# A change to a kernel

A Trainium2 kernel in Tile for eight cores. Each change is traced through the code before it is run; then its result is given, and at the end why.

## The inputs

From the reference program:

~~~python
kernel_name = 'mk_metaformer_d1_conv_nchw128_r2_fd9990'
~~~

The reference program's inputs, by name, type and shape, before any split over the cores:

~~~text
x: bfloat16 [16, 64, 36, 100]
L0_conv_w_d: bfloat16 [64, 64, 1, 9]
L0_conv_w_u: bfloat16 [64, 64, 1, 9]
L0_conv_w_r: bfloat16 [64, 64, 9, 1]
L0_conv_w_l: bfloat16 [64, 64, 9, 1]
L0_ffn_router_w: bfloat16 [64, 8]
L0_ffn_router_b: bfloat16 [8]
L0_ffn_expert_w: bfloat16 [8, 64, 64]
L0_ffn_expert_b: bfloat16 [8, 64]
~~~

## The kernel

This version passes the check below.

~~~python
from concourse import mybir
from concourse.kernels.custom_comms.mesh import tile_mesh_allgather_device
BF = mybir.dt.bfloat16
F32 = mybir.dt.float32
ALU = mybir.AluOpType
ACTF = mybir.ActivationFunctionType
AX = mybir.AxisListType
ENG = mybir.EngineType
H, W, C = 36, 100, 64
HP = H // 2
WP = W // 2
E = 8
GROUPS = [(w, w + 7) for w in range(93, 8, -7)] + [(4, 9), (0, 4)]
GN = 7 * HP
def input_shard_spec():
    return {"x": (("core_a", "core_b", "hbm"), None, None, None)}
def kernel(tc, ins, outs):
    nc = tc.nc
    with tc.tile_pool(name="const", bufs=1) as cp, \
            tc.tile_pool(name="work", bufs=2) as wk, \
            tc.tile_pool(name="ffn", bufs=6) as fp, \
            tc.psum_pool(name="ps", bufs=1) as pp:
        K = Kernel(tc, nc, ins, outs[0], cp, wk, fp, pp)
        with tc.manual_schedule(engines={ENG.PE, ENG.DVE, ENG.Activation, ENG.Pool}):
            K.prolog()
            K.vertical()
            K.right()
            K.left()
        K.gather()
class Task:
    def __init__(self, eng, cost, fn, deps):
        self.eng, self.cost, self.fn, self.deps = eng, cost, fn, [d for d in deps if d is not None]
        self.slot = None
class Kernel:
    def __init__(self, tc, nc, ins, out, cp, wk, fp, pp):
        self.tc, self.nc, self.ins, self.out = tc, nc, ins, out
        self.cp, self.wk, self.fp, self.pp = cp, wk, fp, pp
    def const(self, name, shape, dt=BF):
        return self.cp.tile(shape, dt, name=name)
    def bank(self, i, shape, dt=F32):
        return self.pp.tile(shape, dt, name=f"bank{i}", tag=f"bank{i}")
    def prolog(self):
        nc, ins, const = self.nc, self.ins, self.const
        x = ins["x"]
        self.XN = XN = const("XN", [128, H, W])
        xn_src = x.rearrange("b c h w -> (b c) h w")
        self.wn = {n: const("wn_" + n, [128, C * 9]) for n in "durl"}
        wsrc = {n: ins["L0_conv_w_" + n].rearrange("o i a b -> o (i a b)") for n in "durl"}
        nc.scalar.dma_start(out=self.wn["d"][0:64], in_=wsrc["d"])
        nc.sync.dma_start(out=XN[:, 0:2], in_=xn_src[:, 0:2])
        nc.sync.dma_start(out=self.wn["d"][64:128], in_=wsrc["d"])
        for h0, h1 in ((2, 6), (6, 16), (16, 36)):
            nc.sync.dma_start(out=XN[:, h0:h1], in_=xn_src[:, h0:h1])
        for n in "url":
            for q in range(2):
                nc.sync.dma_start(out=self.wn[n][q * 64:q * 64 + 64], in_=wsrc[n])
        self.XC = XC = const("XC", [128, 2, HP, W])
        for b in range(2):
            v = x[b].rearrange("c (i q) w -> q c i w", q=2)
            for q in range(2):
                nc.sync.dma_start(out=XC[q * 64:q * 64 + 64, b], in_=v[q])
        self.eps6 = const("eps6", [128, 1], F32)
        nc.vector.memset(self.eps6[:], 1e-6)
        self.eps5 = const("eps5", [128, 1], F32)
        nc.vector.memset(self.eps5[:], 1e-5)
        nc.scalar.preload_act_table_set("natural_log_exp_and_others")
        self.ident = ident = const("ident", [128, 128])
        nc.gpsimd.memset(ident[:], 0.0)
        nc.gpsimd.affine_select(out=ident[:], in_=ident[:], compare_op=ALU.not_equal, fill=1.0,
                                base=0, pattern=[[-1, 128]], channel_multiplier=1)
        self.T = {}
        for n in "durl":
            self.T[n] = const("T_" + n, [128, 10, C])
            nc.gpsimd.memset(self.T[n][0:64, 9], 0.0)
            nc.gpsimd.memset(self.T[n][64:128, 0], 0.0)
        self.Jm = Jm = const("Jm", [128, 128])
        nc.vector.memset(Jm[:], 0.0)
        nc.vector.memset(Jm[0:64, 0:64], 1.0 / 64)
        nc.vector.memset(Jm[64:128, 64:128], 1.0 / 64)
        self.Pm = Pm = const("Pm", [128, 2, 2, 128])
        nc.vector.memset(Pm[:], 0.0)
        self.Cm = Cm = const("Cm", [128, 128])
        nc.vector.tensor_tensor(out=Cm[:], in0=ident[:], in1=Jm[:], op=ALU.subtract)
        for b in range(2):
            s = slice(b * 64, b * 64 + 64)
            for p in range(2):
                nc.vector.tensor_copy(out=Pm[s, b, p, p * 64:p * 64 + 64], in_=Cm[s, s])
        self.RB = RB = const("RB", [128, 2, H, WP + 4])
        self.CB = CB = const("CB", [128, 2, W, HP + 4])
        nc.gpsimd.memset(RB[:, :, :, 0:2], 0.0)
        nc.gpsimd.memset(RB[:, :, :, WP + 2:], 0.0)
        self.W5 = {}
        ln = [self.ln_tasks(c) for c in range(H // 2)]
        ln[0][0]()
        ln[0][1]()
        self.permute("d", 0, nc.vector.tensor_copy)
        ln[0][2]()
        self.permute("d", 1, nc.scalar.copy)
        ln[0][3]()
        ln[0][4]()
        pt = self.w_transpose("d")
        ln[0][5]()
        W5 = self.W5["d"]
        nc.vector.tensor_copy(out=W5[:, 0:3], in_=pt[:, 0:3])
        nc.scalar.copy(out=W5[:, 3:5], in_=pt[:, 3:5])
        self.ln = ln
    def permute(self, n, half, cp):
        src = self.wn[n].rearrange("p (i t) -> p t i", t=9)
        s = slice(half * 64, half * 64 + 64)
        cp(out=self.T[n][s, half:9 + half], in_=src[s])
    def w_transpose(self, n, bank=6):
        nc, T = self.nc, self.T[n]
        self.W5[n] = self.const("W5_" + n, [128, 5, 128])
        pt = self.bank(bank, [128, 5, 128], BF)
        for k in range(5):
            nc.tensor.transpose(pt[:, k], T[:, 2 * k:2 * k + 2].rearrange("p a c -> p (a c)"), self.ident[:])
        return pt
    def ln_tasks(self, c):
        nc, wk = self.nc, self.wk
        h0, h1 = 2 * c, 2 * c + 2
        st = {}
        def d():
            st["d"] = self.bank(2 + c % 2, [128, 2, 2, WP])
            for b in range(2):
                for p in range(2):
                    nc.tensor.matmul(st["d"][:, b], lhsT=self.Pm[:, b, p], rhs=self.XN[:, h0:h1, p::2],
                                     start=(p == 0), stop=(p == 1))
        def sq():
            st["sq"] = wk.tile([128, 2, 2, WP], BF, name="lnsq")
            nc.scalar.activation(out=st["sq"][:], in_=st["d"][:], func=ACTF.Square)
        def var():
            st["v"] = self.bank(4 + c % 2, [128, 2, 2, WP])
            nc.tensor.matmul(st["v"][:], lhsT=self.Jm[:], rhs=st["sq"][:], start=True, stop=True)
        def ln():
            st["rs"] = wk.tile([128, 2, 2, WP], F32, name="lnrs")
            nc.scalar.activation(out=st["rs"][:], in_=st["v"][:], func=ACTF.Ln, bias=self.eps6[:])
        def ex():
            nc.scalar.activation(out=st["rs"][:], in_=st["rs"][:], func=ACTF.Exp, scale=-0.5)
        def mul():
            nc.vector.tensor_tensor(out=self.RB[:, :, h0:h1, 2:WP + 2], in0=st["d"][:], in1=st["rs"][:], op=ALU.mult)
        return [d, sq, var, ln, ex, mul]
    def step(self, b, w5, buf, dst, src, n):
        nc = self.nc
        z = self.bank(b, [128, 64])
        for k in range(5):
            nc.tensor.matmul(z[:, 0:n], lhsT=w5[:, k], rhs=buf[:, b, src, k:k + n], start=(k == 0), stop=(k == 4))
        return z
    def update(self, b, z, buf, dst, n):
        self.nc.vector.scalar_tensor_tensor(out=buf[:, b, dst, 2:n + 2], in0=z[:, 0:n], scalar=0.0,
                                            in1=buf[:, b, dst, 2:n + 2], op0=ALU.max, op1=ALU.add)
    def dummy(self, n):
        z = self.bank(7, [128, 512])
        self.nc.tensor.matmul(z[:, 0:n], lhsT=self.ident[:], rhs=self.Pm.rearrange("p a b c -> p (a b c)")[:, 0:n],
                              start=True, stop=True)
    def relayout(self, h, cp):
        q = h % 2
        for p in range(2):
            cp(out=self.CB[q * 64:q * 64 + 64, :, p::2, 2 + h // 2],
               in_=self.RB[p * 64:p * 64 + 64, :, h, 2:WP + 2])
    def vertical(self):
        nc, RB, CB = self.nc, self.RB, self.CB
        todo = {}
        def at(s, f):
            todo.setdefault(s, []).append(f)
        for c in range(1, H // 2):
            s = 2 * c - 6
            for k, f in enumerate(self.ln[c]):
                at(max(0, s + (0, 1, 2, 3, 3, 4)[k]) if c > 2 else 0, f)
        for i, n in enumerate("url"):
            s0 = 8 + 8 * i
            at(s0, lambda n=n: self.permute(n, 0, nc.gpsimd.tensor_copy))
            at(s0, lambda n=n: self.permute(n, 1, nc.gpsimd.tensor_copy))
            def tr(n=n):
                pt = self.w_transpose(n)
                at_next.append((n, pt))
            at(s0 + 5, tr)
            def ev(n=n):
                for m, pt in at_next:
                    if m == n:
                        nc.scalar.copy(out=self.W5[n][:], in_=pt[:])
            at(s0 + 6, ev)
        at_next = []
        at(1, lambda: nc.gpsimd.memset(CB[:, :, :, 0:2], 0.0))
        at(1, lambda: nc.gpsimd.memset(CB[:, :, :, HP + 2:], 0.0))
        first = todo.pop(0, [])
        for f in first:
            f()
        for h in range(1, H):
            for b in range(2):
                z = self.step(b, self.W5["d"], RB, h, h - 1, WP)
                self.update(b, z, RB, h, WP)
            for f in todo.pop(h, []):
                f()
        assert not todo, todo
        self.ffn_consts()
        self.relayout(0, nc.scalar.copy)
        self.relayout(H - 1, nc.scalar.copy)
        for h in range(H - 2, 1, -1):
            for b in range(2):
                z = self.step(b, self.W5["u"], RB, h, h + 1, WP)
                self.update(b, z, RB, h, WP)
                self.dummy(64)
            self.relayout(h, nc.scalar.copy)
        h = 1
        zs = [self.step(b, self.W5["u"], RB, h, h + 1, WP) for b in range(2)]
        for b in range(2):
            for p in range(2):
                s = slice(p * 64, p * 64 + 64)
                nc.vector.scalar_tensor_tensor(out=CB[64:128, b, p::2, 2], in0=zs[b][s, 0:WP], scalar=0.0,
                                               in1=RB[s, b, h, 2:WP + 2], op0=ALU.max, op1=ALU.add)
    def right(self):
        for w in range(1, W):
            for b in range(2):
                z = self.step(b, self.W5["r"], self.CB, w, w - 1, HP)
                self.update(b, z, self.CB, w, HP)
    def ffn_consts(self):
        nc, ins, const = self.nc, self.ins, self.const
        self.J2 = const("J2", [128, 2])
        nc.gpsimd.memset(self.J2[:], 0.0)
        nc.gpsimd.memset(self.J2[0:64, 0:1], 1.0 / 64)
        nc.gpsimd.memset(self.J2[64:128, 1:2], 1.0 / 64)
        self.Rb = const("Rb", [128, 2, E])
        nc.gpsimd.memset(self.Rb[:], 0.0)
        self.We = const("We", [128, E, 2, C])
        nc.gpsimd.memset(self.We[:], 0.0)
        self.Be = const("Be", [128, 2, C])
        nc.gpsimd.memset(self.Be[:], 0.0)
        self.Sel = const("Sel", [128, E, 128])
        nc.gpsimd.memset(self.Sel[:], 0.0)
        nc.gpsimd.affine_select(out=self.Sel[:], in_=self.Sel[:], compare_op=ALU.not_equal, fill=1.0, base=-16,
                                pattern=[[-1, E], [-8, 2], [0, C]], channel_multiplier=1)
        rbb = const("rbb", [128, E])
        nc.sync.dma_start(out=rbb[:], in_=ins["L0_ffn_router_b"][:].partition_broadcast(128))
        for q in range(2):
            s = slice(q * 64, q * 64 + 64)
            nc.sync.dma_start(out=self.Rb[s, q], in_=ins["L0_ffn_router_w"][:])
            nc.sync.dma_start(out=self.We[s, :, q], in_=ins["L0_ffn_expert_w"].rearrange("e d c -> d e c"))
            nc.sync.dma_start(out=self.Be[q * 8:q * 8 + 8, q], in_=ins["L0_ffn_expert_b"][:])
        self.rbias = const("rbias", [128, E], F32)
        for e in range(E):
            nc.gpsimd.tensor_scalar(out=self.rbias[:, e:e + 1], in0=rbb[:, e:e + 1], scalar1=-e * 2.0 ** -19,
                                    scalar2=1.0, op0=ALU.add, op1=ALU.mult)
        self.NG = 4
        self.gate = [const(f"gate{i}", [128, 2, 128]) for i in range(self.NG)]
        for g in self.gate:
            nc.gpsimd.memset(g[:], 0.0)
        self.OUTS = const("OUTS", [128, 2, HP, W])
    def group_tasks(self, gi, prev):
        nc, fp = self.nc, self.fp
        w0, w1 = GROUPS[gi]
        nw = w1 - w0
        n = nw * HP
        N2 = 2 * n
        tasks, S = [], {}
        def pe(c):
            return c / 1.95 + 2.5
        def dve(c):
            return (65 + c) / 0.96
        def act(c, src=61):
            return (src + c) / 1.2
        def add(name, eng, cost, fn, *deps):
            t = Task(eng, cost, fn, [d if isinstance(d, Task) else (S[d] if d in S else prev.get(d)) for d in deps])
            S[name] = t
            tasks.append(t)
            return t
        B = {}
        gate = self.gate[gi % self.NG]
        def f_t():
            B["t"] = fp.tile([128, 2, GN], BF, name="t")
            nc.gpsimd.tensor_tensor(out=B["t"][:, :, 0:n].rearrange("p b (w i) -> p b w i", i=HP),
                                    in0=self.XC[:, :, :, w0:w1].rearrange("p b i w -> p b w i"),
                                    in1=self.CB[:, :, w0:w1, 2:HP + 2], op=ALU.add)
        add("t", "Pool", 800, f_t)
        def f_d():
            B["d"] = self.bank(1, [128, 2, GN])
            nc.tensor.matmul(B["d"][:, :, 0:n], lhsT=self.Cm[:], rhs=B["t"][:, :, 0:n], start=True, stop=True)
        p_sq = prev.get("sq")
        add("d", "PE", pe(N2), f_d, "t", *([p_sq] if p_sq else []))
        def f_db():
            B["db"] = fp.tile([128, 2, GN], BF, name="db")
            nc.scalar.copy(out=B["db"][:, :, 0:n], in_=B["d"][:, :, 0:n])
        add("db", "ACT", act(N2), f_db, "d")
        def f_sq():
            B["sq"] = fp.tile([128, 2, GN], BF, name="sq")
            nc.scalar.activation(out=B["sq"][:, :, 0:n], in_=B["d"][:, :, 0:n], func=ACTF.Square)
        add("sq", "ACT", act(N2), f_sq, "d")
        def f_vl():
            B["vl"] = vl = self.bank(2, [128, 64])
            B["V"] = vl[0:n, 0:4]
            B["L"] = vl[0:n, 4:36].rearrange("p (g e) -> p g e", e=E)
            for b in range(2):
                nc.tensor.matmul(vl[0:n, 4 + 16 * b:20 + 16 * b], lhsT=B["db"][:, b, 0:n],
                                 rhs=self.Rb.rearrange("p q e -> p (q e)"), start=True, stop=True)
                nc.tensor.matmul(vl[0:n, 2 * b:2 * b + 2], lhsT=B["sq"][:, b, 0:n], rhs=self.J2[:],
                                 start=True, stop=True)
        pl = prev.get("l1")
        add("vl", "PE", 4 * 55, f_vl, "db", "sq", *([pl] if pl else []))
        def small(k):
            return fp.tile([128, 4], F32, name=k)
        def wide(k):
            return fp.tile([128, 4, E], F32, name=k)
        def bc(a):
            return a.unsqueeze(2).to_broadcast([n, 4, E])
        def f_lnv():
            B["lv"] = small("lv")
            nc.scalar.activation(out=B["lv"][0:n], in_=B["V"], func=ACTF.Ln, bias=self.eps5[0:n])
        add("lv", "ACT", act(4) + 93, f_lnv, "vl")
        def f_rs():
            B["rs"] = small("rs")
            nc.scalar.activation(out=B["rs"][0:n], in_=B["lv"][0:n], func=ACTF.Exp, scale=-0.5)
        add("rs", "ACT", act(4, 112), f_rs, "lv")
        def f_l1():
            B["l1"] = wide("l1")
            nc.vector.tensor_tensor(out=B["l1"][0:n], in0=B["L"], in1=bc(B["rs"][0:n]), op=ALU.mult)
        add("l1", "DVE", dve(32), f_l1, "rs")
        def f_l2():
            B["l2"] = wide("l2")
            nc.vector.tensor_tensor(out=B["l2"][0:n], in0=B["l1"][0:n],
                                    in1=self.rbias[0:n].unsqueeze(1).to_broadcast([n, 4, E]), op=ALU.add)
        add("l2", "DVE", dve(32), f_l2, "l1")
        def f_m1():
            B["m1"] = small("m1")
            nc.vector.tensor_reduce(out=B["m1"][0:n], in_=B["l2"][0:n], axis=AX.X, op=ALU.max)
        add("m1", "DVE", dve(32), f_m1, "l2")
        def f_q():
            B["q"] = wide("q")
            nc.vector.tensor_tensor(out=B["q"][0:n], in0=B["l2"][0:n], in1=bc(B["m1"][0:n]), op=ALU.subtract)
        add("q", "DVE", dve(32), f_q, "m1")
        def f_p():
            B["p"] = wide("p")
            nc.scalar.activation(out=B["p"][0:n], in_=B["q"][0:n], func=ACTF.Exp)
        add("p", "ACT", act(32, 112), f_p, "q")
        def f_p2():
            B["p2"] = wide("p2")
            nc.vector.scalar_tensor_tensor(out=B["p2"][0:n], in0=B["q"][0:n], scalar=0.0, in1=B["p"][0:n],
                                           op0=ALU.is_lt, op1=ALU.mult)
        add("p2", "DVE", dve(32), f_p2, "p")
        def f_m2():
            B["m2"] = small("m2")
            nc.vector.tensor_reduce(out=B["m2"][0:n], in_=B["p2"][0:n], axis=AX.X, op=ALU.max)
        add("m2", "DVE", dve(32), f_m2, "p2")
        def f_mask():
            B["mk"] = wide("mk")
            nc.vector.tensor_tensor(out=B["mk"][0:n], in0=B["p"][0:n], in1=bc(B["m2"][0:n]), op=ALU.is_ge)
        add("mk", "DVE", dve(32), f_mask, "m2")
        def f_pm():
            B["pm"] = wide("pm")
            nc.vector.tensor_tensor(out=B["pm"][0:n], in0=B["mk"][0:n], in1=B["p"][0:n], op=ALU.mult)
        add("pm", "DVE", dve(32), f_pm, "mk")
        def f_sm():
            B["sm"] = small("sm")
            nc.vector.tensor_reduce(out=B["sm"][0:n], in_=B["pm"][0:n], axis=AX.X, op=ALU.add)
        add("sm", "DVE", dve(32), f_sm, "pm")
        def f_r():
            B["r"] = small("r")
            nc.vector.reciprocal(out=B["r"][0:n], in_=B["sm"][0:n])
        add("r", "DVE", dve(4), f_r, "sm")
        def f_rr():
            B["rr"] = small("rr")
            nc.vector.tensor_tensor(out=B["rr"][0:n], in0=B["r"][0:n], in1=B["rs"][0:n], op=ALU.mult)
        add("rr", "DVE", dve(4), f_rr, "r")
        def gv(lo):
            return gate[0:n, :, lo:lo + 16].rearrange("p b (q e) -> p b q e", q=2)
        def bc4(a):
            return a.rearrange("p (b q) -> p b q", b=2).unsqueeze(3).to_broadcast([n, 2, 2, E])
        def f_g():
            nc.vector.tensor_tensor(out=gv(0), in0=B["pm"][0:n].rearrange("p (b q) e -> p b q e", b=2),
                                    in1=bc4(B["r"][0:n]), op=ALU.mult)
        add("g", "DVE", dve(32), f_g, "r")
        def f_gs():
            nc.vector.tensor_tensor(out=gv(16), in0=B["pm"][0:n].rearrange("p (b q) e -> p b q e", b=2),
                                    in1=bc4(B["rr"][0:n]), op=ALU.mult)
        add("gs", "DVE", dve(32), f_gs, "rr")
        def f_tr():
            B["gt"] = self.bank(3, [128, 2, GN], BF)
            for b in range(2):
                nc.tensor.transpose(B["gt"][:, b, 0:n], gate[0:n, b], self.ident[0:n, 0:n])
        pg = prev.get("gT")
        add("tr", "PE", 2 * pe(n), f_tr, "g", "gs", *([pg] if pg else []))
        def f_gT():
            B["gT"] = fp.tile([128, 2, GN], BF, name="gT")
            nc.scalar.copy(out=B["gT"][:, :, 0:n], in_=B["gt"][:, :, 0:n])
        add("gT", "ACT", act(N2), f_gT, "tr")
        def f_o0():
            B["o"] = self.bank(7, [128, 2, GN])
            nc.tensor.matmul(B["o"][:, :, 0:n], lhsT=self.Be.rearrange("p q c -> p (q c)"), rhs=B["gT"][:, :, 0:n],
                             start=True, stop=False)
            nc.tensor.matmul(B["o"][:, :, 0:n], lhsT=self.ident[:], rhs=B["t"][:, :, 0:n], start=False, stop=False)
        po = prev.get("out")
        def f_gb(k):
            def f():
                B["gb", k] = self.bank(4 + (4 * gi + k) % 3, [128, 2, 2, GN])
                for j in range(2):
                    nc.tensor.matmul(B["gb", k][:, j, :, 0:n], lhsT=self.Sel[:, 2 * k + j], rhs=B["gT"][:, :, 0:n],
                                     start=True, stop=True)
            return f
        def f_ev(k):
            def f():
                B["gs", k] = fp.tile([128, 2, 2, GN], BF, name=f"gs{k}")
                nc.scalar.copy(out=B["gs", k][:, :, :, 0:n], in_=B["gb", k][:, :, :, 0:n])
            return f
        def f_xg(k):
            def f():
                B["xg", k] = fp.tile([128, 2, 2, GN], BF, name=f"xg{k}")
                nc.vector.tensor_tensor(out=B["xg", k][:, :, :, 0:n], in0=B["gs", k][:, :, :, 0:n],
                                        in1=B["db"][:, :, 0:n].unsqueeze(1).to_broadcast([128, 2, 2, n]), op=ALU.mult)
            return f
        def f_ex(k):
            def f():
                for j in range(2):
                    nc.tensor.matmul(B["o"][:, :, 0:n], lhsT=self.We[:, 2 * k + j].rearrange("p q c -> p (q c)"),
                                     rhs=B["xg", k][:, j, :, 0:n], start=False, stop=(k == 3 and j == 1))
            return f
        gbs = self.gb_users
        for k in range(4):
            dep = [gbs[-3]] if len(gbs) >= 3 else []
            add(("gb", k), "PE", 2 * pe(N2), f_gb(k), "gT", *dep)
            gbs.append(add(("ev", k), "ACT", act(2 * N2), f_ev(k), ("gb", k)))
            add(("xg", k), "DVE", dve(N2), f_xg(k), ("ev", k))
        last = add("o0", "PE", 2 * pe(N2), f_o0, "gT", *([po] if po else []))
        for k in range(4):
            last = add(("ex", k), "PE", 2 * pe(N2), f_ex(k), ("xg", k), last)
        def f_out():
            nc.scalar.copy(out=self.OUTS[:, :, :, w0:w1].rearrange("p b i w -> p b w i"),
                           in_=B["o"][:, :, 0:n].rearrange("p b (w i) -> p b w i", i=HP))
        add("out", "ACT", act(N2), f_out, ("ex", 3))
        return tasks, S
    def left(self):
        nc, CB = self.nc, self.CB
        self.gb_users = []
        SLOT = 287.0
        cap = {"PE": SLOT - 66, "DVE": SLOT - 54, "ACT": SLOT - 5, "Pool": SLOT}
        debt = {e: 0.0 for e in cap}
        pending, prev, gi, slot = [], {}, 0, 0
        def run_slot(slot):
            for e in cap:
                debt[e] = max(0.0, debt[e] - cap[e])
            for t in list(pending):
                if debt[t.eng] >= cap[t.eng] * 0.75:
                    continue
                if all(d.slot is not None and d.slot < slot for d in t.deps):
                    t.slot = slot
                    t.fn()
                    debt[t.eng] += t.cost
                    pending.remove(t)
        for w in range(W - 2, 0, -1):
            z = self.bank(0, [128, 2, HP])
            for k in range(5):
                nc.tensor.matmul(z[:], lhsT=self.W5["l"][:, k], rhs=CB[:, :, w + 1, k:k + HP],
                                 start=(k == 0), stop=(k == 4))
            nc.vector.scalar_tensor_tensor(out=CB[:, :, w, 2:HP + 2], in0=z[:], scalar=0.0,
                                           in1=CB[:, :, w, 2:HP + 2], op0=ALU.max, op1=ALU.add)
            for _ in range(2):
                run_slot(slot)
                slot += 1
            while gi < len(GROUPS) and GROUPS[gi][0] >= w or (w == 1 and gi < len(GROUPS)):
                tasks, prev = self.group_tasks(gi, prev)
                pending += tasks
                gi += 1
        print("left-over tasks", len(pending))
        cap = {e: SLOT for e in cap}
        while pending:
            run_slot(slot)
            slot += 1
        print("slots", slot)
    def gather(self):
        nc, tc = self.nc, self.tc
        every = self.const("every", [128, 8, 2 * HP * W])
        tile_mesh_allgather_device(tc, every[:], self.OUTS.rearrange("p b i w -> p (b i w)"), "R p f -> S p R f",
                                   replica_groups=[list(range(8))])
        ov = self.out.rearrange("n c (i q) w -> n q c i w", q=2)
        for r in range(8):
            for b in range(2):
                for q in range(2):
                    eng = nc.sync if q == 0 else nc.scalar
                    eng.dma_start(out=ov[2 * r + b, q],
                                  in_=every[q * 64:q * 64 + 64, r, b * HP * W:(b + 1) * HP * W].rearrange(
                                      "p (i w) -> p i w", w=W))
~~~

## The check

Each version is built for the chip and then run in the instruction-level simulator with its race detector on. The run must end, and the outputs must be finite and agree with the reference within bounds. A version can fail by a data race, a semaphore race, a deadlock, NaN or inf, wrong values, a read of memory that it has not written, or a refusal by the build. The simulator fills memory that was never written with NaN and refuses most reads of bytes that still belong to an earlier tile. Tile gives a tile its slot at its first write; tiles of one tag take their slots in the order in which the code first writes them, while other ready work may be reordered; a deadlock over slots is found when the kernel is built. The race detector takes semaphore waits and drains, with what follows from them, as order. Queue order serves between TensorE's matmuls and transposes, except in the row-tile case below; on another engine it does not order a compute instruction's write after an earlier compute instruction's read, whatever the distance. It also counts as data races, when nothing orders them, two engines on one PSUM bank and 32-partition quadrant, reads included; two matmuls from different row tiles of one tiling mode into one bank and quadrant; and two Pool instructions in which different Q7 cores both read or both write the same 16 partitions, the cores being counted from each operand's start partition. A wait on an engine's compute instruction covers its earlier compute instructions. Most reads of SBUF or PSUM bytes last written under another tensor's name are refused, padding included.

## Change 1, to the kernel above

~~~diff
--- before.py
+++ after.py
@@ -12,6 +12,8 @@
 E = 8
 GROUPS = [(w, w + 7) for w in range(93, 8, -7)] + [(4, 9), (0, 4)]
 GN = 7 * HP
+POOLED = (0,)
+DIRECT = (2,)
 def input_shard_spec():
     return {"x": (("core_a", "core_b", "hbm"), None, None, None)}
 def kernel(tc, ins, outs):
@@ -23,17 +25,70 @@
         K = Kernel(tc, nc, ins, outs[0], cp, wk, fp, pp)
         with tc.manual_schedule(engines={ENG.PE, ENG.DVE, ENG.Activation, ENG.Pool}):
             K.prolog()
-            K.vertical()
-            K.right()
-            K.left()
+            K.sweeps()
         K.gather()
 class Task:
-    def __init__(self, eng, cost, fn, deps):
-        self.eng, self.cost, self.fn, self.deps = eng, cost, fn, [d for d in deps if d is not None]
-        self.slot = None
+    def __init__(self, eng, cost, fn, deps, at=0.0):
+        self.eng, self.cost, self.fn, self.at = eng, cost, fn, at
+        self.deps = [d for d in deps if d is not None]
+        self.start = self.end = None
+class Plan:
+    TAIL = {"PE": 210.0, "DVE": 160.0, "ACT": 190.0, "Pool": 180.0}
+    def __init__(self):
+        self.windows = {e: [] for e in self.TAIL}
+        self.events = []
+        self.tasks = []
+    def chain(self, eng, start, dur, fn, guard=8.0):
+        self.windows[eng].append((start - guard, start + dur + guard))
+        self.events.append((start, len(self.events), fn))
+    def task(self, eng, cost, fn, deps=(), at=0.0):
+        t = Task(eng, cost, fn, deps, at)
+        self.tasks.append(t)
+        return t
+    def run(self, limit):
+        for w in self.windows.values():
+            w.sort()
+        free = {e: 0.0 for e in self.windows}
+        wi = {e: 0 for e in self.windows}
+        pending = list(self.tasks)
+        while pending:
+            best = None
+            for t in pending:
+                ready = t.at
+                for d in t.deps:
+                    if d.end is None:
+                        ready = None
+                        break
+                    ready = max(ready, d.end + self.TAIL[d.eng])
+                if ready is None:
+                    continue
+                e = t.eng
+                start = max(free[e], ready)
+                ws = self.windows[e]
+                i = wi[e]
+                while i < len(ws) and ws[i][0] < start + t.cost:
+                    if ws[i][1] > start:
+                        start = ws[i][1]
+                    i += 1
+                if best is None or start < best[0]:
+                    best = (start, t)
+                    if start <= free[e]:
+                        pass
+            start, t = best
+            t.start, t.end = start, start + t.cost
+            free[t.eng] = t.end
+            ws = self.windows[t.eng]
+            while wi[t.eng] < len(ws) and ws[wi[t.eng]][1] <= start:
+                wi[t.eng] += 1
+            pending.remove(t)
+            self.events.append((start, len(self.events), t.fn))
+        print("plan end", max(t.end for t in self.tasks), "chain end", limit)
+        for _, _, fn in sorted(self.events, key=lambda e: e[:2]):
+            fn()
 class Kernel:
     def __init__(self, tc, nc, ins, out, cp, wk, fp, pp):
         self.tc, self.nc, self.ins, self.out = tc, nc, ins, out
+        self.ln_last = []
         self.cp, self.wk, self.fp, self.pp = cp, wk, fp, pp
     def const(self, name, shape, dt=BF):
         return self.cp.tile(shape, dt, name=name)
@@ -90,55 +145,57 @@
         nc.gpsimd.memset(RB[:, :, :, 0:2], 0.0)
         nc.gpsimd.memset(RB[:, :, :, WP + 2:], 0.0)
         self.W5 = {}
-        ln = [self.ln_tasks(c) for c in range(H // 2)]
-        ln[0][0]()
-        ln[0][1]()
+        st = self.ln_stages(0)
+        st[0][2](0)
+        st[0][2](1)
+        st[1][2]()
         self.permute("d", 0, nc.vector.tensor_copy)
-        ln[0][2]()
+        st[2][2]()
         self.permute("d", 1, nc.scalar.copy)
-        ln[0][3]()
-        ln[0][4]()
+        st[3][2]()
+        st[4][2]()
         pt = self.w_transpose("d")
-        ln[0][5]()
+        for k in range(5):
+            self.w_transpose_k("d", pt, k)
+        st[5][2]()
         W5 = self.W5["d"]
         nc.vector.tensor_copy(out=W5[:, 0:3], in_=pt[:, 0:3])
         nc.scalar.copy(out=W5[:, 3:5], in_=pt[:, 3:5])
-        self.ln = ln
     def permute(self, n, half, cp):
         src = self.wn[n].rearrange("p (i t) -> p t i", t=9)
         s = slice(half * 64, half * 64 + 64)
         cp(out=self.T[n][s, half:9 + half], in_=src[s])
     def w_transpose(self, n, bank=6):
-        nc, T = self.nc, self.T[n]
         self.W5[n] = self.const("W5_" + n, [128, 5, 128])
-        pt = self.bank(bank, [128, 5, 128], BF)
-        for k in range(5):
-            nc.tensor.transpose(pt[:, k], T[:, 2 * k:2 * k + 2].rearrange("p a c -> p (a c)"), self.ident[:])
-        return pt
-    def ln_tasks(self, c):
+        return self.bank(bank, [128, 5, 128], BF)
+    def w_transpose_k(self, n, pt, k):
+        self.nc.tensor.transpose(pt[:, k], self.T[n][:, 2 * k:2 * k + 2].rearrange("p a c -> p (a c)"), self.ident[:])
+    def ln_stages(self, c):
         nc, wk = self.nc, self.wk
         h0, h1 = 2 * c, 2 * c + 2
         st = {}
-        def d():
-            st["d"] = self.bank(2 + c % 2, [128, 2, 2, WP])
-            for b in range(2):
-                for p in range(2):
-                    nc.tensor.matmul(st["d"][:, b], lhsT=self.Pm[:, b, p], rhs=self.XN[:, h0:h1, p::2],
-                                     start=(p == 0), stop=(p == 1))
+        def d(b):
+            if b == 0:
+                bank = self.bank(2 + c % 4, [128, 512])
+                st["d"] = bank[:, 0:200].rearrange("p (b h w) -> p b h w", b=2, h=2)
+                st["v"] = bank[:, 256:456].rearrange("p (b h w) -> p b h w", b=2, h=2)
+            for p in range(2):
+                nc.tensor.matmul(st["d"][:, b], lhsT=self.Pm[:, b, p], rhs=self.XN[:, h0:h1, p::2],
+                                 start=(p == 0), stop=(p == 1))
         def sq():
             st["sq"] = wk.tile([128, 2, 2, WP], BF, name="lnsq")
-            nc.scalar.activation(out=st["sq"][:], in_=st["d"][:], func=ACTF.Square)
+            nc.scalar.activation(out=st["sq"][:], in_=st["d"], func=ACTF.Square)
         def var():
-            st["v"] = self.bank(4 + c % 2, [128, 2, 2, WP])
-            nc.tensor.matmul(st["v"][:], lhsT=self.Jm[:], rhs=st["sq"][:], start=True, stop=True)
+            nc.tensor.matmul(st["v"], lhsT=self.Jm[:], rhs=st["sq"][:], start=True, stop=True)
         def ln():
             st["rs"] = wk.tile([128, 2, 2, WP], F32, name="lnrs")
-            nc.scalar.activation(out=st["rs"][:], in_=st["v"][:], func=ACTF.Ln, bias=self.eps6[:])
+            nc.scalar.activation(out=st["rs"][:], in_=st["v"], func=ACTF.Ln, bias=self.eps6[:])
         def ex():
             nc.scalar.activation(out=st["rs"][:], in_=st["rs"][:], func=ACTF.Exp, scale=-0.5)
         def mul():
-            nc.vector.tensor_tensor(out=self.RB[:, :, h0:h1, 2:WP + 2], in0=st["d"][:], in1=st["rs"][:], op=ALU.mult)
-        return [d, sq, var, ln, ex, mul]
+            nc.vector.tensor_tensor(out=self.RB[:, :, h0:h1, 2:WP + 2], in0=st["d"], in1=st["rs"][:], op=ALU.mult)
+        return [("PE", 130, d), ("ACT", 218, sq), ("PE", 130, var), ("ACT", 311, ln), ("ACT", 260, ex),
+                ("DVE", 277, mul)]
     def step(self, b, w5, buf, dst, src, n):
         nc = self.nc
         z = self.bank(b, [128, 64])
@@ -152,67 +209,96 @@
         z = self.bank(7, [128, 512])
         self.nc.tensor.matmul(z[:, 0:n], lhsT=self.ident[:], rhs=self.Pm.rearrange("p a b c -> p (a b c)")[:, 0:n],
                               start=True, stop=True)
-    def relayout(self, h, cp):
+    def relayout(self, P, h, at):
         q = h % 2
         for p in range(2):
-            cp(out=self.CB[q * 64:q * 64 + 64, :, p::2, 2 + h // 2],
-               in_=self.RB[p * 64:p * 64 + 64, :, h, 2:WP + 2])
-    def vertical(self):
+            P.task("ACT", 180, lambda p=p: self.nc.scalar.copy(
+                out=self.CB[q * 64:q * 64 + 64, :, p::2, 2 + h // 2],
+                in_=self.RB[p * 64:p * 64 + 64, :, h, 2:WP + 2]), [], at)
+    def sweeps(self):
         nc, RB, CB = self.nc, self.RB, self.CB
-        todo = {}
-        def at(s, f):
-            todo.setdefault(s, []).append(f)
+        P = Plan()
+        D2P, P2D = 150.0, 196.0
+        T = 0.0
+        def pair(w5, buf, dst, src, n, burst, hold, dummy=0):
+            for b in range(2):
+                st = {}
+                def mm(b=b, st=st):
+                    st["z"] = self.step(b, self.W5[w5], buf, dst, src, n)
+                    if dummy and b == 1:
+                        self.dummy(dummy)
+                def up(b=b, st=st):
+                    self.update(b, st["z"], buf, dst, n)
+                off = b * max(burst, hold)
+                P.chain("PE", T + off, burst + (dummy / 1.95 if b else 0), mm)
+                P.chain("DVE", T + off + burst + P2D, hold, up)
+            return burst + P2D + hold + D2P
         for c in range(1, H // 2):
-            s = 2 * c - 6
-            for k, f in enumerate(self.ln[c]):
-                at(max(0, s + (0, 1, 2, 3, 3, 4)[k]) if c > 2 else 0, f)
+            prev = [self.ln_last[-4]] if len(self.ln_last) >= 4 else []
+            stages = self.ln_stages(c)
+            (_, cost, d), rest = stages[0], stages[1:]
+            t = P.task("PE", cost, lambda d=d: d(0), prev)
+            t = P.task("PE", cost, lambda d=d: d(1), [t])
+            for eng, cost, f in rest:
+                t = P.task(eng, cost, f, [t])
+            self.ln_last.append(t)
+        for h in range(1, H):
+            T += pair("d", RB, h, h - 1, WP, 140, 121) + 20
+        last = None
         for i, n in enumerate("url"):
-            s0 = 8 + 8 * i
-            at(s0, lambda n=n: self.permute(n, 0, nc.gpsimd.tensor_copy))
-            at(s0, lambda n=n: self.permute(n, 1, nc.gpsimd.tensor_copy))
-            def tr(n=n):
-                pt = self.w_transpose(n)
-                at_next.append((n, pt))
-            at(s0 + 5, tr)
-            def ev(n=n):
-                for m, pt in at_next:
-                    if m == n:
-                        nc.scalar.copy(out=self.W5[n][:], in_=pt[:])
-            at(s0 + 6, ev)
-        at_next = []
-        at(1, lambda: nc.gpsimd.memset(CB[:, :, :, 0:2], 0.0))
-        at(1, lambda: nc.gpsimd.memset(CB[:, :, :, HP + 2:], 0.0))
-        first = todo.pop(0, [])
-        for f in first:
-            f()
-        for h in range(1, H):
+            at = 2000.0 + 6000 * i
+            ps = [P.task("Pool", 1150, lambda n=n, q=q: self.permute(n, q, nc.gpsimd.tensor_copy), [], at)
+                  for q in range(2)]
+            box = {}
+            def first(n=n, box=box):
+                box["pt"] = self.w_transpose(n)
+                self.w_transpose_k(n, box["pt"], 0)
+            t = P.task("PE", 110, first, ps + [last])
+            for k in range(1, 5):
+                t = P.task("PE", 110, lambda n=n, k=k, box=box: self.w_transpose_k(n, box["pt"], k), [t])
+            last = P.task("ACT", 584, lambda n=n, box=box: nc.scalar.copy(out=self.W5[n][:], in_=box["pt"][:]), [t])
+        P.task("Pool", 400, lambda: nc.gpsimd.memset(CB[:, :, :, 0:2], 0.0), [], 1000)
+        P.task("Pool", 400, lambda: nc.gpsimd.memset(CB[:, :, :, HP + 2:], 0.0), [], 1000)
+        P.task("Pool", 3000, self.ffn_consts, [], T)
+        for h in (0, H - 1):
+            self.relayout(P, h, T + 200)
+        for h in range(H - 2, 1, -1):
+            T += pair("u", RB, h, h + 1, WP, 140, 121, 100) + 2
+            self.relayout(P, h, T + 100)
+        h = 1
+        zs = []
+        P.chain("PE", T, 280, lambda: zs.extend(self.step(b, self.W5["u"], RB, h, h + 1, WP) for b in range(2)))
+        def row1():
             for b in range(2):
-                z = self.step(b, self.W5["d"], RB, h, h - 1, WP)
-                self.update(b, z, RB, h, WP)
-            for f in todo.pop(h, []):
-                f()
-        assert not todo, todo
-        self.ffn_consts()
-        self.relayout(0, nc.scalar.copy)
-        self.relayout(H - 1, nc.scalar.copy)
-        for h in range(H - 2, 1, -1):
-            for b in range(2):
-                z = self.step(b, self.W5["u"], RB, h, h + 1, WP)
-                self.update(b, z, RB, h, WP)
-                self.dummy(64)
-            self.relayout(h, nc.scalar.copy)
-        h = 1
-        zs = [self.step(b, self.W5["u"], RB, h, h + 1, WP) for b in range(2)]
-        for b in range(2):
-            for p in range(2):
-                s = slice(p * 64, p * 64 + 64)
-                nc.vector.scalar_tensor_tensor(out=CB[64:128, b, p::2, 2], in0=zs[b][s, 0:WP], scalar=0.0,
-                                               in1=RB[s, b, h, 2:WP + 2], op0=ALU.max, op1=ALU.add)
-    def right(self):
+                for p in range(2):
+                    s = slice(p * 64, p * 64 + 64)
+                    nc.vector.scalar_tensor_tensor(out=CB[64:128, b, p::2, 2], in0=zs[b][s, 0:WP], scalar=0.0,
+                                                   in1=RB[s, b, h, 2:WP + 2], op0=ALU.max, op1=ALU.add)
+        P.chain("DVE", T + 140 + P2D, 484, row1)
+        T += 140 + P2D + 484 + D2P
         for w in range(1, W):
-            for b in range(2):
-                z = self.step(b, self.W5["r"], self.CB, w, w - 1, HP)
-                self.update(b, z, self.CB, w, HP)
+            T += pair("r", CB, w, w - 1, HP, 90, 87, 272) + 2
+        self.gb_users = []
+        prev, prevs, gi = {}, [], 0
+        period = 575.0
+        for w in range(W - 2, 0, -1):
+            box = {}
+            def mm(w=w, box=box):
+                box["z"] = z = self.bank(0, [128, 2, HP])
+                for k in range(5):
+                    nc.tensor.matmul(z[:], lhsT=self.W5["l"][:, k], rhs=CB[:, :, w + 1, k:k + HP],
+                                     start=(k == 0), stop=(k == 4))
+            def up(w=w, box=box):
+                nc.vector.scalar_tensor_tensor(out=CB[:, :, w, 2:HP + 2], in0=box["z"][:], scalar=0.0,
+                                               in1=CB[:, :, w, 2:HP + 2], op0=ALU.max, op1=ALU.add)
+            P.chain("PE", T, 100, mm)
+            P.chain("DVE", T + 296, 106, up)
+            T += period
+            while gi < len(GROUPS) and (GROUPS[gi][0] >= w or w == 1):
+                prev = self.group_tasks(P, gi, prev, T, prevs[-4]["out"] if len(prevs) >= 4 else None)
+                prevs.append(prev)
+                gi += 1
+        P.run(T)
     def ffn_consts(self):
         nc, ins, const = self.nc, self.ins, self.const
         self.J2 = const("J2", [128, 2])
@@ -245,13 +331,13 @@
         for g in self.gate:
             nc.gpsimd.memset(g[:], 0.0)
         self.OUTS = const("OUTS", [128, 2, HP, W])
-    def group_tasks(self, gi, prev):
+    def group_tasks(self, P, gi, prev, at, free):
         nc, fp = self.nc, self.fp
         w0, w1 = GROUPS[gi]
         nw = w1 - w0
         n = nw * HP
         N2 = 2 * n
-        tasks, S = [], {}
+        S = {}
         def pe(c):
             return c / 1.95 + 2.5
         def dve(c):
@@ -259,18 +345,19 @@
         def act(c, src=61):
             return (src + c) / 1.2
         def add(name, eng, cost, fn, *deps):
-            t = Task(eng, cost, fn, [d if isinstance(d, Task) else (S[d] if d in S else prev.get(d)) for d in deps])
+            t = P.task(eng, cost, fn, [d if isinstance(d, Task) else S[d] for d in deps if d is not None],
+                       at if name == "t" else 0.0)
             S[name] = t
-            tasks.append(t)
             return t
         B = {}
-        gate = self.gate[gi % self.NG]
+        gate = [None]
         def f_t():
             B["t"] = fp.tile([128, 2, GN], BF, name="t")
+            gate[0] = self.gate[gi % self.NG]
             nc.gpsimd.tensor_tensor(out=B["t"][:, :, 0:n].rearrange("p b (w i) -> p b w i", i=HP),
                                     in0=self.XC[:, :, :, w0:w1].rearrange("p b i w -> p b w i"),
                                     in1=self.CB[:, :, w0:w1, 2:HP + 2], op=ALU.add)
-        add("t", "Pool", 800, f_t)
+        add("t", "Pool", 25 + 3 * N2, f_t, free)
         def f_d():
             B["d"] = self.bank(1, [128, 2, GN])
             nc.tensor.matmul(B["d"][:, :, 0:n], lhsT=self.Cm[:], rhs=B["t"][:, :, 0:n], start=True, stop=True)
@@ -360,7 +447,7 @@
             nc.vector.tensor_tensor(out=B["rr"][0:n], in0=B["r"][0:n], in1=B["rs"][0:n], op=ALU.mult)
         add("rr", "DVE", dve(4), f_rr, "r")
         def gv(lo):
-            return gate[0:n, :, lo:lo + 16].rearrange("p b (q e) -> p b q e", q=2)
+            return gate[0][0:n, :, lo:lo + 16].rearrange("p b (q e) -> p b q e", q=2)
         def bc4(a):
             return a.rearrange("p (b q) -> p b q", b=2).unsqueeze(3).to_broadcast([n, 2, 2, E])
         def f_g():
@@ -374,7 +461,7 @@
         def f_tr():
             B["gt"] = self.bank(3, [128, 2, GN], BF)
             for b in range(2):
-                nc.tensor.transpose(B["gt"][:, b, 0:n], gate[0:n, b], self.ident[0:n, 0:n])
+                nc.tensor.transpose(B["gt"][:, b, 0:n], gate[0][0:n, b], self.ident[0:n, 0:n])
         pg = prev.get("gT")
         add("tr", "PE", 2 * pe(n), f_tr, "g", "gs", *([pg] if pg else []))
         def f_gT():
@@ -399,11 +486,11 @@
                 B["gs", k] = fp.tile([128, 2, 2, GN], BF, name=f"gs{k}")
                 nc.scalar.copy(out=B["gs", k][:, :, :, 0:n], in_=B["gb", k][:, :, :, 0:n])
             return f
-        def f_xg(k):
+        def f_xg(k, eng, src):
             def f():
                 B["xg", k] = fp.tile([128, 2, 2, GN], BF, name=f"xg{k}")
-                nc.vector.tensor_tensor(out=B["xg", k][:, :, :, 0:n], in0=B["gs", k][:, :, :, 0:n],
-                                        in1=B["db"][:, :, 0:n].unsqueeze(1).to_broadcast([128, 2, 2, n]), op=ALU.mult)
+                eng.tensor_tensor(out=B["xg", k][:, :, :, 0:n], in0=B[src, k][:, :, :, 0:n],
+                                  in1=B["db"][:, :, 0:n].unsqueeze(1).to_broadcast([128, 2, 2, n]), op=ALU.mult)
             return f
         def f_ex(k):
             def f():
@@ -415,8 +502,14 @@
         for k in range(4):
             dep = [gbs[-3]] if len(gbs) >= 3 else []
             add(("gb", k), "PE", 2 * pe(N2), f_gb(k), "gT", *dep)
+            if k in DIRECT:
+                gbs.append(add(("xg", k), "DVE", dve(2 * N2), f_xg(k, nc.vector, "gb"), ("gb", k)))
+                continue
             gbs.append(add(("ev", k), "ACT", act(2 * N2), f_ev(k), ("gb", k)))
-            add(("xg", k), "DVE", dve(N2), f_xg(k), ("ev", k))
+            if k in POOLED:
+                add(("xg", k), "Pool", 185 + 1.9 * 2 * N2, f_xg(k, nc.gpsimd, "gs"), ("ev", k))
+            else:
+                add(("xg", k), "DVE", dve(N2), f_xg(k, nc.vector, "gs"), ("ev", k))
         last = add("o0", "PE", 2 * pe(N2), f_o0, "gT", *([po] if po else []))
         for k in range(4):
             last = add(("ex", k), "PE", 2 * pe(N2), f_ex(k), ("xg", k), last)
@@ -424,45 +517,7 @@
             nc.scalar.copy(out=self.OUTS[:, :, :, w0:w1].rearrange("p b i w -> p b w i"),
                            in_=B["o"][:, :, 0:n].rearrange("p b (w i) -> p b w i", i=HP))
         add("out", "ACT", act(N2), f_out, ("ex", 3))
-        return tasks, S
-    def left(self):
-        nc, CB = self.nc, self.CB
-        self.gb_users = []
-        SLOT = 287.0
-        cap = {"PE": SLOT - 66, "DVE": SLOT - 54, "ACT": SLOT - 5, "Pool": SLOT}
-        debt = {e: 0.0 for e in cap}
-        pending, prev, gi, slot = [], {}, 0, 0
-        def run_slot(slot):
-            for e in cap:
-                debt[e] = max(0.0, debt[e] - cap[e])
-            for t in list(pending):
-                if debt[t.eng] >= cap[t.eng] * 0.75:
-                    continue
-                if all(d.slot is not None and d.slot < slot for d in t.deps):
-                    t.slot = slot
-                    t.fn()
-                    debt[t.eng] += t.cost
-                    pending.remove(t)
-        for w in range(W - 2, 0, -1):
-            z = self.bank(0, [128, 2, HP])
-            for k in range(5):
-                nc.tensor.matmul(z[:], lhsT=self.W5["l"][:, k], rhs=CB[:, :, w + 1, k:k + HP],
-                                 start=(k == 0), stop=(k == 4))
-            nc.vector.scalar_tensor_tensor(out=CB[:, :, w, 2:HP + 2], in0=z[:], scalar=0.0,
-                                           in1=CB[:, :, w, 2:HP + 2], op0=ALU.max, op1=ALU.add)
-            for _ in range(2):
-                run_slot(slot)
-                slot += 1
-            while gi < len(GROUPS) and GROUPS[gi][0] >= w or (w == 1 and gi < len(GROUPS)):
-                tasks, prev = self.group_tasks(gi, prev)
-                pending += tasks
-                gi += 1
-        print("left-over tasks", len(pending))
-        cap = {e: SLOT for e in cap}
-        while pending:
-            run_slot(slot)
-            slot += 1
-        print("slots", slot)
+        return S
     def gather(self):
         nc, tc = self.nc, self.tc
         every = self.const("every", [128, 8, 2 * HP * W])
~~~

### Trace

1. The diff, hunk by hunk.
 - `POOLED`, `DIRECT`: per-k engine choice for `xg`.
 - `K.sweeps()` replaces the vertical, right and left calls.
 - `Task` gains `at`, `start`, `end`. `Plan` holds fixed chain windows and floating tasks, then calls every fn in order of planned start.
 - Prolog: LN of chunk 0 goes through `ln_stages(0)`; W transposes go one k at a time (bank 6).
 - `ln_stages`: `d` and `v` share one bank, `bank(2 + c % 4)`, columns 0:200 and 256:456; tags lnsq and lnrs (bufs=2) stay.
 - `relayout` becomes ACT tasks with an `at`.
 - `sweeps`: LN tasks c=1..17, chains d, u, r, l, transposes, CB memsets, ffn_consts, groups.
 - `group_tasks`: tasks go into the plan, `free` is the out of four groups back, `gate` is a late-bound list, `xg` runs on Pool for k=0 and from PSUM on DVE for k=2.
 - `left` is removed.

2. Operand legality of the new forms. DIRECT reads `B["gb", 2]` in PSUM and `db` in SBUF, which is one PSUM tensor input on VectorE. POOLED reads `gs` and `db`, both in SBUF, so GpSimd touches no PSUM. The `v` columns end at 456 and fit in 512 fp32. The d matmuls use `start=(p == 0)` per b in one bank, but b=0's group closes before b=1's first matmul. `var`'s start clears bits, not data, as the Trainium skill's PSUM page says, so `d` stays readable by `mul`. These operands are legal.

3. Does sharing a tag deadlock? lnrs has 2 slots, while `prev = [self.ln_last[-4]]` lets four chunks run. A cycle would close if ln(c+2) stood ahead of ex(c) on ACT. After ln(c) ends, ex(c) is ready 190 later, and only one ln of 311 can start in that space. When it ends, ex(c) is ready and stands earlier in `pending`, and the test `start < best[0]` keeps the earlier entry on a tie. Thus ex(c) precedes ln(c+2). For banks, c=5 reuses c=1's bank 3 and depends on c=1's mul. No slot cycle appears here.

4. What orders a chain event against the tasks that feed it? `chain` appends `(start, len(self.events), fn)` with a fixed start. `run` moves only tasks, and no chain carries deps. The fns are called by `sorted(self.events, ...)`. Tile derives dependencies from the order in which the code issues accesses, so a chain issued before its feeding task gets no wait for it. The old code issued every stage of chunks 1 and 2 in `first` before h=1; that block is gone. The question is whether mul(c) is planned before the update that reads row 2c.

5. Chain times. `pair("d", ..., 140, 121)` returns 140+196+121+150 = 607, and 20 more gives 627 per row. For h=1, T=0: PE windows [-8,148] and [132,288]; DVE updates at 336 and 476. For h=2, T=627: PE windows cover [619,915]; updates start at 963 and 1103. For h=3, T=1254: PE windows cover [1246,1542].

6. LN chunk 1 by hand. Stage `d(0)` on PE, cost 130, cannot fit before 288: 288–418. `d(1)` depends on it with `TAIL["PE"]` 210: ready 628, inside h=2's window, so 915–1045. `sq` is ready at 1255 and runs to 1473. `var` is ready at 1663; chunk 3's `d(0)` takes 1542–1672, so var runs 1672–1802. `ln` 2012–2323. `ex` is ready at 2513, but chunk 2's `ln` starts at 2509 and ends at 2820, so ex runs 2820–3080. `mul` on DVE is ready at 3270, no earlier.

7. Compare. The update for h=2 has start 963 and runs `in1=buf[:, b, dst, 2:n + 2]`, that is RB[:, 0, 2, 2:52]. The mul that first writes rows 2 and 3 of RB has start 3270 or later, so it is issued afterwards. Even adding the stage costs alone without windows, 130+130+218+130+311+260 = 1179, exceeds 963, so no tie or packing choice rescues it.

8. Does another line write RB row 2 beforehand? RB is a const tile. The prolog writes `RB[:, :, :, 0:2]`, `RB[:, :, :, WP + 2:]` and, through `st[5][2]()` for c=0, rows 0 and 1. Columns 2:52 of row 2 have no writer before that update. Row 1 at h=1 is covered by chunk 0. The first bad access is therefore update h=2, b=0, on VectorE.

9. A later chunk for scale: row 4 belongs to c=2. Its update is at 3*627+336 = 2217. Chunk 2's ex runs 3080–3340, so its mul is ready at 3530, late as well. For the end of the sweep, c=17's row 34 is updated at 33*627+336 = 21027. A chunk needs three PE slots of about two per 627, roughly 940 per chunk against 1254 consumed, so late chunks may catch up. That does not help row 2. The update's write to row 2 is followed by the late mul writing the same bytes; Tile orders those, so this is no race.

10. Remaining places, briefly.
 - The Pool permutes that feed the transposes for u, r, l have `at` 2000, 8000, 14000, well before the u chain at 35*627 = 21945.
 - Relayout of row h starts 100 past a T already advanced beyond its update.
 - Each group's `t` has `at` T after the sweep step that completes its columns.
 - `row1` keeps h=1, which no later loop rebinds.
 - `free` bounds groups to four in flight against bufs=6.
 No earlier build fault shows.

11. Weighing. No data race or slot cycle was found. What is certain on every schedule is that the second downward update adds RB row 2 before any instruction has written it. Those bytes hold the simulator's NaN fill, and the h=3 matmul would take the result onward; the first thing met is the read of unwritten memory. The forecast is failure by a read of never-written memory, with a NaN report as the nearest alternative.

Verdict before the run: it reads memory that it has not written, or goes out of bounds (chance of passing: 4 in 100).

### Result

The version read memory that it had not written, or went out of bounds.

~~~text
concourse.bass_interp.WorkerFailure: Worker process crashed during simulation: 1 (exit code 1), 2 (exit code 1), 3 (exit code 1), 4 (exit code 1), 5 (exit code 1), 6 (exit code 1), 7 (exit code 1), 8 (exit code 1)
Worker 1 raised RuntimeError: Attempt to read data for sbuf tensor RB_164 (id: 22) accessed memory that's uninitialized
(The other workers' errors are in this exception's `raised`, and on stderr.)
~~~

## Trying a fix

Steps 4 to 8 found it: the uninitialized `RB_164` is `RB`, read by the h=2 update planned at 963, before chunk 1's `mul` at 3270. A repair can make each downward update issue its chunk's unissued LN tasks first, whatever their planned starts.

~~~diff
--- before.py
+++ after.py
@@ -33,4 +33,12 @@
         self.deps = [d for d in deps if d is not None]
         self.start = self.end = None
+        self.issued = False
+    def issue(self):
+        if self.issued:
+            return
+        self.issued = True
+        for d in self.deps:
+            d.issue()
+        self.fn()
 class Plan:
     TAIL = {"PE": 210.0, "DVE": 160.0, "ACT": 190.0, "Pool": 180.0}
@@ -82,5 +90,5 @@
                 wi[t.eng] += 1
             pending.remove(t)
-            self.events.append((start, len(self.events), t.fn))
+            self.events.append((start, len(self.events), t.issue))
         print("plan end", max(t.end for t in self.tasks), "chain end", limit)
         for _, _, fn in sorted(self.events, key=lambda e: e[:2]):
@@ -221,5 +229,5 @@
         D2P, P2D = 150.0, 196.0
         T = 0.0
-        def pair(w5, buf, dst, src, n, burst, hold, dummy=0):
+        def pair(w5, buf, dst, src, n, burst, hold, dummy=0, need=None):
             for b in range(2):
                 st = {}
@@ -229,4 +237,6 @@
                         self.dummy(dummy)
                 def up(b=b, st=st):
+                    if need is not None:
+                        need.issue()
                     self.update(b, st["z"], buf, dst, n)
                 off = b * max(burst, hold)
@@ -244,5 +254,5 @@
             self.ln_last.append(t)
         for h in range(1, H):
-            T += pair("d", RB, h, h - 1, WP, 140, 121) + 20
+            T += pair("d", RB, h, h - 1, WP, 140, 121, need=self.ln_last[h // 2 - 1] if h > 1 else None) + 20
         last = None
         for i, n in enumerate("url"):
~~~

Each update of rows 2c and 2c+1 now follows chunk c's `mul` in the code, so Tile sees the write first; each task is issued once, after its deps. Advancing only the oldest chunk should keep two `lnrs` slots and the four banks free of a cycle. The left sweep never ran before, so a later fault in the pooled or direct `xg` could still show. Chance of passing: 84 in 100.

The patched version passed the check.

The run confirms that with this order the build, every read and the outputs pass; it was not run on a chip. The patch cures the fault, but issued-early stages leave their planned places beside the chain windows. "chunk 1's `mul` at 3270" is loose: 3270 is its ready time, and the DVE windows push its start to 3740. The `u`, `r` and `l` chains still rely on planned times for `W5` and `CB`; `need`, as written, belongs to `pair` and names one task, so the `l` chain and the many `relayout` tasks would need it widened.

## Why change 1 failed

Tile takes dependencies from the order in which the code issues accesses, and `Plan.run` makes that order from `sorted(self.events, key=lambda e: e[:2])`, where a chain event has a fixed start and no deps. The passing kernel was protected by `first`, which issued all stages of chunks 1 and 2 before h=1, and by `s = 2 * c - 6`, which placed each later chunk's `mul` right after the updates of row 2c-2. A chip would be harmed: the update adds stale bytes, row 3's matmul reads them, and `mul` then overwrites the row (not run).

The trace in hindsight. The forecast was right. Steps 4 to 7 decided it: fixed chain starts without deps, the update's time, chunk 1's ready time, and the sum of costs that needs no packing argument. Step 8 closed the last way out by listing RB's other writers.

Step 9's "late chunks may catch up" stayed a guess and was not needed; the patched version does not depend on it, since `need` is passed for each h above 1. The first result settles that the build accepts the failing version, and that the simulator stops at the unwritten read instead of reporting NaN later. Step 3's slot question is supported by both versions having been built. The pass of the patched version shows no second fault in the order that it issues.

To carry over. When a planner sorts fixed-time events together with movable tasks before Tile sees them, check each fixed event's time against the planned start of every task whose write it must see, and of every task that must read what it overwrites, starting with the earliest ones.
